# A change to a kernel

A Trainium2 kernel in Tile. Each change is traced through the code before it is run; then its result is given, and at the end why.

## The inputs

The reference program's inputs, by name, type and shape:

~~~text
x: float32 [1, 128, 256]
ctx_768: float32 [1, 12544, 192]
L0_xattn_Wq: float32 [256, 256]
L0_xattn_bq: float32 [256]
L0_xattn_Wk: float32 [192, 256]
L0_xattn_bk: float32 [256]
L0_xattn_Wv: float32 [192, 256]
L0_xattn_bv: float32 [256]
L0_xattn_W1: float32 [256, 512]
L0_xattn_b1: float32 [512]
L0_xattn_W2: float32 [512, 256]
L0_xattn_b2: float32 [256]
L0_attn_c_attn_w: float32 [256, 768]
L0_attn_c_attn_b: float32 [768]
L0_attn_c_proj_w: float32 [256, 256]
L0_attn_c_proj_b: float32 [256]
L0_ffn_Wg: float32 [256, 8]
L0_ffn_bg: float32 [8]
L0_ffn_W1: float32 [8, 256, 1024]
L0_ffn_b1: float32 [8, 1024]
L0_ffn_W2: float32 [8, 1024, 256]
L0_ffn_b2: float32 [8, 256]
L1_xattn_Wq: float32 [256, 1024]
L1_xattn_Wk: float32 [192, 1024]
L1_xattn_Wv: float32 [192, 1024]
L1_xattn_Wo: float32 [1024, 256]
L1_xattn_bo: float32 [256]
L1_attn_W: float32 [256, 256]
L1_ffn_router_kernel_DE: float32 [256, 8]
L1_ffn_kernel_gating_EDF: float32 [8, 256, 512]
L1_ffn_kernel_up_EDF: float32 [8, 256, 512]
L1_ffn_kernel_down_EFD: float32 [8, 512, 256]
~~~

## The kernel

This version passes the check below. Parts that the changes do not touch are left out, as marked.

~~~python
from contextlib import ExitStack, contextmanager
import concourse.bass as bass
import concourse.tile as tile
from concourse import mybir
from concourse.masks import make_identity
from concourse._compat import with_exitstack
F32 = mybir.dt.float32
AF = mybir.ActivationFunctionType
ALU = mybir.AluOpType
AX = mybir.AxisListType
P = 128
D = 256
C = 192
SK = 12544
NH = 16
NE = 8
KB = 512
SB = 1024
RING = 27
EPS = 1e-5
ROW_BV, ROW_XB2, ROW_AV, ROW_PROJ, ROW_BO, ROW_BG = 0, 256, 512, 768, 1024, 1280
ROWS = 1288
COL_BQ, COL_BK, COL_XB1, COL_AQK, COL_B1 = 0, 2, 4, 8, 12
COLS = 76
@with_exitstack
def perceiver(ctx: ExitStack, tc: tile.TileContext, a: dict, out: bass.AP):
    nc = tc.nc
    const = ctx.enter_context(tc.tile_pool(name="const", bufs=1))
    ring = ctx.enter_context(tc.tile_pool(name="ring", bufs=RING))
    xp = ctx.enter_context(tc.tile_pool(name="xp", bufs=2))
    small = ctx.enter_context(tc.tile_pool(name="small", bufs=4))
    banks = {}
    @contextmanager
    def psum_pool(name, w):
        with tc.tile_pool(name=name, bufs=2, space=bass.MemoryType.PSUM) as pool:
            banks["pool"], banks["w"] = pool, w
            yield pool
    def ps_s(name):
        return banks["pool"].tile([P, 2, KB], F32, tag="s", name=name)
    def ps_w(name):
        return banks["pool"].tile([P, KB], F32, tag="w", name=name, bufs=banks["w"])
    def slot(name):
        return ring.tile([P, 2 * KB], F32, tag="p", name=name)
    def slot_weight(name, ap):
        k, n = ap.shape
        t = slot(name)[:, : (k // P) * n].rearrange("p (c n) -> p c n", n=n)
        nc.sync.dma_start(t, ap.rearrange("(c p) n -> p c n", p=P))
        return t
    ps_wide, ps_t, ps_mm = ps_s, ps_w, ps_w
    x = xp.tile([P, D], F32, tag="x", name="x0")
    nc.sync.dma_start(x, a["x"][0])
    def weight(pool, name, ap, tag=None):
        k, n = ap.shape
        t = pool.tile([P, k // P, n], F32, tag=tag or name, name=name)
        nc.sync.dma_start(t, ap.rearrange("(c p) n -> p c n", p=P))
        return t
    def context_weight(pool, name, ap):
        n = ap.shape[1]
        lo = pool.tile([P, n], F32, tag=name + "_lo", name=name + "_lo")
        hi = pool.tile([P, n], F32, tag=name + "_hi", name=name + "_hi")
        nc.sync.dma_start(lo, ap[0:P, :])
        nc.sync.dma_start(hi[0:64, :], ap[P:C, :])
        nc.sync.dma_start(hi[64:P, :], ap[P:C, :])
        return lo, hi
    ident = const.tile([P, P], F32, name="ident")
    make_identity(nc, ident)
    ones = const.tile([P, P], F32, name="ones")
    nc.gpsimd.memset(ones, 1.0)
    headmask = const.tile([P, 8], F32, name="headmask")
# ... lines 70 to 78 left out
    parity = const.tile([P, 2], F32, name="parity")
    for u in range(2):
        nc.vector.tensor_reduce(
            parity[:, u : u + 1], headmask.rearrange("p (i u) -> p u i", u=2)[:, u, :], AX.X, ALU.add
        )
    causal = const.tile([P, P], F32, name="causal")
# ... lines 85 to 89 left out
    rank = const.tile([P, NE], F32, name="rank")
    for e in range(NE):
        nc.gpsimd.memset(rank[:, e : e + 1], float(NE - e))
    eps = const.tile([P, 1], F32, name="eps")
    nc.gpsimd.memset(eps, EPS)
    rows = const.tile([1, ROWS], F32, name="rows")
    cols = const.tile([P, COLS], F32, name="cols")
    nc.sync.dma_start(cols, a["cols"])
    nc.sync.dma_start(rows, a["rows"])
    def add_row(ps, off, n, start=False, rows=rows):
        nc.tensor.matmul(ps, ones[0:1, :], rows[0:1, off : off + n], start=start, stop=True)
    def layernorm(x, name):
        stats = small.tile([P, nc.vector.BN_STATS_DIM], F32, tag="bnst", name=name + "_st")
        nc.vector.bn_stats(stats, x)
        mv = small.tile([P, nc.vector.BN_AGGR_DIM], F32, tag="bnmv", name=name + "_mv")
        nc.vector.bn_aggr(mv, stats)
        std = small.tile([P, 1], F32, tag="std", name=name + "_std")
        nc.scalar.activation(std, mv[:, 1:2], AF.Sqrt, bias=eps)
        rstd = small.tile([P, 1], F32, tag="rstd", name=name + "_rstd")
        nc.vector.reciprocal(rstd, std)
        xn = xp.tile([P, D], F32, tag="xn", name=name)
        nc.vector.tensor_scalar(xn, x, mv[:, 0:1], rstd, ALU.subtract, ALU.mult)
        return xn, transposed(xp, xn, 2, name + "T", tag="xnT")
    def transposed(pool, t, n, name, tag):
        tT = pool.tile([P, n, P], F32, tag=tag, name=name)
        for g in range(0, n, 4):
            m = min(4, n - g)
            pt = ps_t(f"{name}_ps{g}")
            for i in range(m):
                nc.tensor.transpose(pt[:, i * P : (i + 1) * P], t[:, (g + i) * P : (g + i + 1) * P], ident)
            nc.vector.tensor_copy(tT[:, g : g + m, :].rearrange("p c n -> p (c n)"), pt[:, : m * P])
        return tT
    def residual(x, ps, name):
        y = xp.tile([P, D], F32, tag="x", name=name)
        nc.vector.tensor_tensor(y, ps, x, ALU.add)
        return y
    def block_diagonal(pool, qT, chunk, qbd):
        nc.vector.tensor_tensor(
            qbd[:, 8 * chunk : 8 * chunk + 8, :],
            qT.unsqueeze(1).to_broadcast([P, 8, P]),
            headmask.unsqueeze(2).to_broadcast([P, 8, P]),
            ALU.mult,
        )
    def normalised(pool, acc, hd, name):
        rden = small.tile([P, NH], F32, tag="rden", name=name + "_rden")
        nc.vector.reciprocal(rden, acc[:, :, hd])
        o = pool.tile([P, NH, hd], F32, tag="o", name=name)
        nc.vector.tensor_tensor(
            o, acc[:, :, 0:hd], rden.unsqueeze(2).to_broadcast([P, NH, hd]), ALU.mult
        )
        return o.rearrange("p h d -> p (h d)")
    NS = (SK + SB - 1) // SB
    def load_context(pool, name, s, bufs):
        k0 = s * SB
        n = min(SB, SK - k0)
        h = n // 2
        lo = pool.tile([P, SB], F32, tag="ctx_lo", name=name + "_lo", bufs=bufs)
        hi = pool.tile([P, SB // 2], F32, tag="ctx_hi", name=name + "_hi", bufs=bufs)
        nc.sync.dma_start(lo[:, :n], a["ctxT"][0:P, k0 : k0 + n])
        for r in range(2):
            nc.sync.dma_start(
                hi[64 * r : 64 * r + 64, :h], a["ctxT"][P:C, k0 + r * h : k0 + (r + 1) * h]
            )
        return lo, hi, h
    def project_keys(name, wk, cx, j):
        lo, hi, h = cx
        ps = [ps_w(f"{name}_{r}") for r in range(2)]
        js = slice(j * P, (j + 1) * P)
        def tiled():
            for r in range(2):
                rs = slice(64 * r, 64 * r + 64)
                nc.tensor.matmul(ps[r][:, :h], wk[1][rs, js], hi[rs, :h], start=True, stop=False)
        def whole(r):
            nc.tensor.matmul(ps[r][:, :h], wk[0][:, js], lo[:, r * h : (r + 1) * h], start=False, stop=True)
        return ps, tiled, whole
    def project_values(name, wv, cx, j):
        lo, hi, h = cx
        ps = [ps_w(f"{name}_{r}") for r in range(2)]
        js = slice(j * P, (j + 1) * P)
        def tiled():
            for kc in range(h // P):
                ks = slice(kc * P, (kc + 1) * P)
                for r in range(2):
                    rs = slice(64 * r, 64 * r + 64)
                    nc.tensor.matmul(
                        ps[r][:, ks], hi[rs, ks], wv[1][rs, js], start=(kc == 0), stop=False,
                        skip_group_check=True,
                    )
        def whole(r):
            for kc in range(h // P):
                nc.tensor.matmul(
                    ps[r][:, kc * P : (kc + 1) * P], lo[:, r * h + kc * P : r * h + (kc + 1) * P],
                    wv[0][:, js], start=False, stop=True, skip_group_check=True,
                )
        return ps, tiled, whole
    def turned(pt, src):
        m = src.shape[1]
        for i in range(m):
            nc.tensor.transpose(pt[:, i * P : (i + 1) * P], src[:, i, :], ident)
        return pt[:, : m * P].rearrange("p (m q) -> p m q", q=P)
    def spread_column(dst, col):
        nc.tensor.transpose(dst, col.to_broadcast([P, P]), ident)
    def evacuated(i, dst, src):
        if i:
            nc.scalar.copy(dst, src)
        else:
            nc.vector.tensor_copy(dst, src)
    def router(logits, name):
        nmax = small.tile([P, 1], F32, tag="r_nmax", name=name + "_nmax")
        nc.vector.tensor_reduce(nmax, logits, AX.X, ALU.max, negate=True)
        pr = small.tile([P, NE], F32, tag="r_e", name=name + "_e")
        nc.scalar.activation(pr, logits, AF.Exp, bias=nmax)
        tot = small.tile([P, 1], F32, tag="r_tot", name=name + "_tot")
        nc.vector.tensor_reduce(tot, pr, AX.X, ALU.add)
        rtot = small.tile([P, 1], F32, tag="r_rtot", name=name + "_rtot")
        nc.vector.reciprocal(rtot, tot)
        prob = small.tile([P, NE], F32, tag="r_p", name=name + "_p")
        nc.vector.tensor_scalar(prob, pr, rtot, None, ALU.mult)
        best = []
        for i in range(2):
            m = small.tile([P, 1], F32, tag=f"r_m{i}", name=f"{name}_m{i}")
            nc.vector.tensor_reduce(m, prob, AX.X, ALU.max)
            at = small.tile([P, NE], F32, tag=f"r_at{i}", name=f"{name}_at{i}")
            nc.vector.scalar_tensor_tensor(at, prob, m, rank, ALU.is_equal, ALU.mult)
            first = small.tile([P, 1], F32, tag=f"r_first{i}", name=f"{name}_first{i}")
            nc.vector.tensor_reduce(first, at, AX.X, ALU.max)
            oh = small.tile([P, NE], F32, tag=f"r_oh{i}", name=f"{name}_oh{i}")
            nc.vector.tensor_scalar(oh, at, first, None, ALU.is_equal)
            best.append((m, oh))
            if i == 0:
                rest = small.tile([P, NE], F32, tag="r_rest", name=name + "_rest")
# ... lines 221 to 223 left out
    def combined(best, ws, scale, name):
        w = small.tile([P, NE], F32, tag="r_w", name=name + "_w")
        nc.vector.tensor_scalar(w, best[0][1], ws[0], None, ALU.mult)
        w2 = small.tile([P, NE], F32, tag="r_w2", name=name + "_w2")
        nc.vector.scalar_tensor_tensor(w2, best[1][1], ws[1], w, ALU.mult, ALU.add)
        w3 = small.tile([P, NE], F32, tag="r_w3", name=name + "_w3")
        nc.vector.tensor_scalar(w3, w2, scale, None, ALU.mult)
        return w3
    with tc.tile_pool(name="l0w", bufs=1) as lw:
        xwq = slot_weight("xwq", a["L0_xattn_Wq"])
        xwk = context_weight(lw, "xwk", a["L0_xattn_Wk"])
        xwv = context_weight(lw, "xwv", a["L0_xattn_Wv"])
        with psum_pool("ps0", 2) as pp, tc.tile_pool(name="l0x", bufs=1) as work:
            AHEAD, LAG = 4, 13
            NV = 5
            sbs = [(j, s) for j in range(2) for s in range(NS)]
            groups = [(m, g) for m, (j, s) in enumerate(sbs) for g in range(min(SB, SK - s * SB) // 256)]
            per_octet = len(groups) // 2
            first = [t % per_octet % 10 == 0 for t in range(len(groups))]
            last = [t + 1 == len(groups) or first[t + 1] for t in range(len(groups))]
            range_of, start_of = [], []
            for t in range(len(groups)):
                if first[t]:
                    start_of.append(t)
                range_of.append(len(start_of) - 1)
            last_of = [t for t in range(len(groups)) if last[t]]
            kTs, ps, mx, folded, spreads, kept, os, deferred = {}, {}, {}, {}, {}, {}, {}, {}
            vs = [work.tile([P, 8, 152], F32, name=f"x0_v{i}") for i in range(NV)]
            for v in vs:
                nc.gpsimd.memset(v, 1.0)
            NR = len(start_of)
            accs = work.tile([P, NR, 8, 17], F32, name="x0_accs")
            negmax = work.tile([P, NR, 8], F32, name="x0_negmax")
            ctxs = {}
            _, xnT = layernorm(x, "ln0")
            pb = ps_mm("bvb_ps")
            add_row(pb[:, :D], ROW_BV, D, start=True)
            bvb = work.tile([P, D], F32, name="bvb")
            nc.vector.tensor_copy(bvb, pb[:, :D])
            qz = work.tile([P, 2, 2, P], F32, name="x0_qz")
            for j in range(2):
                pq = ps_mm(f"x0_pq{j}")
# ... lines 266 to 269 left out
                qT = work.tile([P, P], F32, tag="qT", name=f"x0_qT{j}", bufs=2)
# ... lines 271 to 275 left out
            def pieces(t):
                if t >= len(groups):
                    return []
                m, g = groups[t]
                j, s = sbs[m]
                if g == 0:
                    ctxs[m] = load_context(work, f"x0_ctx{m}", s, 2)
                    kTs[m] = work.tile([P, SB], F32, tag="kT", name=f"x0_kT{m}", bufs=3)
                lo, hi, h = ctxs[m]
                v = vs[m % NV]
                bias = cols[:, COL_BK + j : COL_BK + j + 1]
                work_of = {"k": ([], [], []), "v": ([], [], [])}
                def keys_out(r, src):
                    nc.vector.tensor_scalar(kTs[m][:, r * h : (r + 1) * h], src[:, :h], bias, None, ALU.add)
                def values_out(r, src):
                    n = h // P
                    nc.vector.tensor_copy(
                        v[:, r * n : (r + 1) * n, 0:136].rearrange("p k (h d) -> p k h d", d=17)[:, :, :, 0:16],
                        src[:, :h].rearrange("p (k h d) -> p k h d", h=8, d=16),
                    )
                def first_half(kind, make, w, evacuate):
                    unit = make(f"x0_{kind}{m}", w, ctxs[m], j)
                    tiled, whole, out = work_of[kind]
                    tiled.append(unit[1])
                    whole.append(lambda: unit[2](0))
                    out.append(lambda: evacuate(0, unit[0][0]))
                    deferred[m, kind] = lambda: unit[2](1), lambda: evacuate(1, unit[0][1])
                def second_half(kind):
                    for part, f in zip(work_of[kind][1:], deferred.pop((m, kind))):
                        part.append(f)
                short = s == NS - 1
                if g == 0:
                    first_half("k", project_keys, xwk, keys_out)
                if g == 1 or short:
                    second_half("k")
                if g == 2 or short:
                    first_half("v", project_values, xwv, values_out)
                if g == 3 or short:
                    second_half("v")
                return [f for kind in "kv" for part in work_of[kind] for f in part]
            def scores(t):
                m, g = groups[t]
                st = [ps_s(f"x0_s{t}_{k}") for k in range(2)]
                for c in range(2):
                    ks = slice((2 * g + c) * P, (2 * g + c + 1) * P)
                    for i in range(4):
                        rs = slice(32 * i, 32 * i + 32)
                        nc.tensor.matmul(
                            st[i // 2][:, i % 2, 256 * c : 256 * c + 256], kTs[m][rs, ks],
                            qz[rs, sbs[m][0]].rearrange("p u q -> p (u q)"), start=True, stop=True,
                        )
                return st
            def keep(t, st):
                b = range_of[t]
                ps[t] = [slot(f"x0_p{t}_{k}") for k in range(2)]
                if t == start_of[b] + 1:
                    mx[b] = work.tile([P, 2, 2, KB], F32, tag="mx", name=f"x0_mx{b}")
                for k in range(2):
                    nc.scalar.copy(ps[t][k], st[k].rearrange("p a n -> p (a n)"))
                    if first[t]:
                        continue
                    m = mx[b][:, 1 - k]
                    old = ps[t - 1][1 - k].rearrange("p (a n) -> p a n", a=2) if t == start_of[b] + 1 else m
                    nc.vector.tensor_tensor(m, st[1 - k], old, ALU.max)
            def fold(b):
                folded[b] = work.tile([P, 2, 2, 256], F32, tag="folded", name=f"x0_folded{b}")
                for k in (1, 0):
                    m = mx[b][:, k].rearrange("p a (c n) -> p a c n", c=2)
                    nc.vector.tensor_tensor(folded[b][:, k], m[:, :, 0], m[:, :, 1], ALU.max)
            def bank_m(name):
                return pp.tile([P, KB], F32, tag="m", name=name, bufs=1)
            def range_maximum(b):
                free = last_of[b] - LAG + 4 >= start_of[b]
                for k in (1, 0):
                    pt = bank_m(f"x0_mt{b}_1") if k and free else ps_w(f"x0_mt{b}_{k}")
                    pt = turned(pt, folded[b][:, k].rearrange("p a (u q) -> p (a u) q", q=P))
                    nc.vector.tensor_reduce(
                        negmax[:, b].rearrange("p (u i) -> p i u", u=2)[:, 2 * k : 2 * k + 2],
                        pt.rearrange("p (a u) q -> p a u q", u=2), AX.X, ALU.max, negate=True,
                    )
            def range_spread(b):
                pbs = [x.rearrange("p (a n) -> p a n", a=2) for x in (ps_w(f"x0_mb{b}"), bank_m(f"x0_m{b}"))]
                kept[b] = pbs[1]
                for k in range(2):
                    for i in range(2):
                        for u in range(2):
                            h = 4 * u + 2 * k + i
                            spread_column(pbs[k][:, i, u * P : (u + 1) * P], negmax[:, b, h : h + 1])
                return pbs
            def range_spread_out(b, pbs):
                spreads[b] = work.tile([P, 3, 256], F32, tag="spread", name=f"x0_spread{b}", bufs=2)
                for k in range(2):
                    n = 2 - k
                    nc.scalar.copy(spreads[b][:, 2 * k : 2 * k + n], pbs[k][:, :n])
            def shares(t):
                return (2, 1) if t + LAG - 1 < len(groups) else (2, 0)
            def shift(engine, t, k, banks, by):
                if banks.stop > banks.start:
                    v = ps[t][k].rearrange("p (a c n) -> p a c n", a=2, c=2)[:, banks]
                    n = banks.stop - banks.start
                    engine.tensor_tensor(v, v, by[:, banks].unsqueeze(2).to_broadcast([P, n, 2, 256]), ALU.add)
            def shifted_gpsimd(t):
                for k in range(2):
                    shift(nc.gpsimd, t, k, slice(0, shares(t)[k]), spreads[range_of[t]][:, 2 * k :])
            def shifted_vector(t):
                shift(nc.vector, t, 1, slice(shares(t)[1], 2), kept[range_of[t]])
            def exponent(t, k):
                nc.scalar.activation(ps[t][k], ps[t][k], AF.Exp)
            def attend(t):
                m, g = groups[t]
                b = range_of[t]
                if first[t]:
                    os[b] = pp.tile([P, KB], F32, tag="o", name=f"x0_o{b}", bufs=1)
                p = ps.pop(t)
                v = vs[m % NV]
                for c in range(2):
                    for u in range(2):
                        for i in range(4):
                            n0 = KB * (i % 2) + 256 * c + P * u
                            nc.tensor.matmul(
                                os[b][32 * i : 32 * i + 32, u * P : (u + 1) * P],
                                v[:, 2 * g + c, 17 * (2 * i + u) : 17 * (2 * i + u) + 32],
                                p[i // 2][:, n0 : n0 + P],
                                start=(first[t] and c == 0 and u == 0), stop=(last[t] and c == 1),
                                skip_group_check=True,
                            )
            def collected(b):
                oT = work.tile([P, 2, P], F32, tag="oT", name=f"x0_oT{b}", bufs=1)
                nc.vector.tensor_copy(oT.rearrange("p u q -> p (u q)"), os.pop(b)[:, 0:256])
                return oT
            def gather(b, oT):
                pt = turned(ps_w(f"x0_ot{b}"), oT)
                nc.vector.tensor_copy(
                    accs[:, b].rearrange("p (u i) d -> p u i d", u=2),
                    pt.rearrange("p u (i d) -> p u i d", i=4)[:, :, :, 0:17],
                )
            with tc.manual_schedule():
                for t in range(AHEAD):
                    for f in pieces(t):
                        f()
                oTs = {}
                for t in range(len(groups) + LAG + 1):
                    e, o = t - LAG + 1, t - LAG
                    e = e if 0 <= e < len(groups) else None
                    o = o if 0 <= o < len(groups) else None
                    st = scores(t) if t < len(groups) else None
                    b = range_of[t - 2] if 2 <= t < len(groups) + 2 and last[t - 2] else None
                    spread = range_spread(b) if b is not None else None
                    if o is not None:
                        attend(o)
                    if e is not None:
                        shifted_gpsimd(e)
                        if first[e]:
                            shifted_vector(e)
                    if t < len(groups):
                        keep(t, st)
                    if b is not None:
                        range_spread_out(b, spread)
                    if e is not None:
                        for k in range(2):
                            exponent(e, k)
                    if 0 <= t - LAG + 2 < len(groups) and not first[t - LAG + 2]:
                        shifted_vector(t - LAG + 2)
                    if 1 <= t < len(groups) + 1 and last[t - 1]:
                        fold(range_of[t - 1])
                        range_maximum(range_of[t - 1])
                    if o is not None and last[o]:
                        oTs[range_of[o]] = collected(range_of[o])
                    for f in pieces(t + AHEAD):
                        f()
                    if t > LAG and last[t - LAG - 1]:
                        b = range_of[t - LAG - 1]
                        gather(b, oTs.pop(b))
                nr = NR // 2
                acc = work.tile([P, 2, 8, 17], F32, name="x0_acc")
                allneg = small.tile([P, 2, 8], F32, tag="allneg", name="x0_allneg")
                by_octet = negmax.rearrange("p (j b) h -> p j b h", j=2)
                nc.vector.tensor_reduce(allneg, by_octet.rearrange("p j b h -> p j h b"), AX.X, ALU.min)
                fall = work.tile([P, 2, nr, 8], F32, name="x0_fall")
                nc.vector.tensor_tensor(
                    fall, allneg.unsqueeze(2).to_broadcast([P, 2, nr, 8]), by_octet, ALU.subtract
                )
                nc.scalar.activation(fall, fall, AF.Exp)
                nc.vector.tensor_tensor(
                    accs, accs, fall.rearrange("p j b h -> p (j b) h").unsqueeze(3).to_broadcast([P, NR, 8, 17]),
                    ALU.mult,
                )
                for j in range(2):
                    nc.vector.tensor_reduce(
                        acc[:, j].rearrange("p h d -> p (h d)"),
                        accs[:, j * nr : (j + 1) * nr].rearrange("p b h d -> p (h d) b"), AX.X, ALU.add,
                    )
            xw1 = slot_weight("xw1", a["L0_xattn_W1"])
# ... lines 469 to 472 left out
            for j in range(2):
                rden = small.tile([P, 8], F32, tag="rden", name=f"x0_rden{j}")
# ... lines 475 to 491 left out
            for f in range(4):
                nc.vector.tensor_scalar(
                    hT[:, f, :], ph[:, f * P : (f + 1) * P], cols[:, COL_XB1 + f : COL_XB1 + f + 1], 0.0,
                    ALU.add, ALU.max,
                )
            py = ps_mm("x0_py")
# ... lines 498 to 502 left out
        with tc.tile_pool(name="l0a", bufs=1) as work:
            _, xnT = layernorm(x, "ln1")
            qbd = work.tile([P, NH, P], F32, tag="qbd", name="a0_qbd")
            kT = work.tile([P, 2, P], F32, name="a0_kT")
            for j in range(4):
# ... lines 508 to 513 left out
                if j < 2:
                    qT = work.tile([P, P], F32, tag="qT", name=f"a0_qT{j}", bufs=2)
                    nc.vector.tensor_scalar(qT, pq[:, :P], b, 0.25, ALU.add, ALU.mult)
                    block_diagonal(work, qT, j, qbd)
                else:
                    nc.scalar.activation(kT[:, j - 2, :], pq[:, :P], AF.Identity, bias=b)
            pv = ps_mm("a0_pv")
# ... lines 521 to 523 left out
            v = work.tile([P, NH, 17], F32, name="a0_v")
            nc.gpsimd.memset(v[:, :, 16:17], 1.0)
            nc.vector.tensor_copy(v[:, :, 0:16], pv[:, :D].rearrange("p (h d) -> p h d", d=16))
            acc = work.tile([P, NH, 17], F32, name="a0_acc")
            for g in range(2):
                st = ps_wide(f"a0_s{g}").rearrange("p a (b n) -> p (a b) n", n=P)
                for e in range(8):
                    nc.tensor.matmul(st[:, e, :], qbd[:, 8 * g + e, :], kT[:, g, :], start=True, stop=True)
                sm = work.tile([P, 8, P], F32, tag="sm", name=f"a0_sm{g}", bufs=2)
                nc.vector.tensor_tensor(sm, st, causal.unsqueeze(1).to_broadcast([P, 8, P]), ALU.add)
                nmax = small.tile([P, 8], F32, tag="a_nmax", name=f"a0_nmax{g}")
                nc.vector.tensor_reduce(nmax, sm, AX.X, ALU.max, negate=True)
                sh = work.tile([P, 8, P], F32, tag="sh", name=f"a0_sh{g}", bufs=2)
                nc.vector.tensor_tensor(sh, sm, nmax.unsqueeze(2).to_broadcast([P, 8, P]), ALU.add)
                p = work.tile([P, 8, P], F32, tag="ap", name=f"a0_p{g}", bufs=2)
# ... lines 539 to 541 left out
                for e in range(8):
                    nc.tensor.matmul(
                        av[:, e * 17 : (e + 1) * 17], pT[:, e, :], v[:, 8 * g + e, :], start=True, stop=True
                    )
                nc.vector.tensor_copy(
# ... lines 547 to 555 left out
    lw = ctx.enter_context(tc.tile_pool(name="l1w", bufs=1))
# ... lines 557 to 559 left out
    with tc.tile_pool(name="l0f", bufs=2) as work:
# ... lines 561 to 563 left out
        _, xnT = layernorm(x, "ln2")
# ... lines 565 to 569 left out
        den = small.tile([P, 1], F32, tag="den", name="f0_den")
        nc.vector.tensor_scalar(den, best[0][0], best[1][0], 1e-6, ALU.add, ALU.add)
        rden = small.tile([P, 1], F32, tag="rden1", name="f0_rden")
        nc.vector.reciprocal(rden, den)
        we = combined(best, (best[0][0], best[1][0]), rden, "f0")
        for e in range(NE):
            w1 = [slot_weight(f"f0_w1_{e}_{c}", a["L0_ffn_W1"][e, c * P : (c + 1) * P]) for c in range(2)]
            w2 = [slot_weight(f"f0_w2_{e}_{c}", a["L0_ffn_W2"][e, c * 512 : (c + 1) * 512]) for c in range(2)]
            st = ps_wide(f"f0_h{e}").rearrange("p a (b n) -> p (a b) n", n=P)
            for f in range(8):
                for c in range(2):
                    nc.tensor.matmul(
                        st[:, f, :], w1[c][:, 0, f * P : (f + 1) * P], xnT[:, c, :], start=(c == 0), stop=(c == 1)
                    )
            hb = work.tile([P, 8, P], F32, tag="hb", name=f"f0_hb{e}")
            b1 = cols[:, COL_B1 + 8 * e : COL_B1 + 8 * e + 8]
            nc.vector.tensor_tensor(hb, st, b1.unsqueeze(2).to_broadcast([P, 8, P]), ALU.add)
            hT = work.tile([P, 8, P], F32, tag="hT", name=f"f0_hT{e}")
            nc.scalar.activation(hT, hb, AF.Gelu_apprx_tanh)
# ... lines 589 to 592 left out
            y = xp.tile([P, D], F32, tag="x", name=f"x3_{e}")
            nc.vector.scalar_tensor_tensor(y, py[:, :D], we[:, e : e + 1], x, ALU.mult, ALU.add)
            x = y
    with tc.tile_pool(name="l1x", bufs=1) as work:
        ywk = context_weight(work, "ywk", a["L1_xattn_Wk"])
        ywv = context_weight(work, "ywv", a["L1_xattn_Wv"])
        PASSES, LAG = NH // 2, NS + 1
        periods = [(j, s) for j in range(PASSES) for s in range(NS)]
        NP = len(periods)
        ctxs, kTs, vs, ps, mx, sums, spreads, os = {}, {}, {}, {}, {}, {}, {}, {}
        folded, negm = {}, {}
        _, xnT = layernorm(x, "ln3")
        ywq = [slot_weight(f"ywq{c}", a["L1_xattn_Wq"][c * P : (c + 1) * P]) for c in range(2)]
        qT = work.tile([P, 8, P], F32, name="x1_qT")
# ... lines 607 to 618 left out
        oT = work.tile([P, 8, P], F32, name="x1_oT")
        def tiles_of(s):
            n = min(SB, SK - s * SB) // P
            return [(0, 4), (4, 4)] if n == 8 else [(0, n)]
        def context(t):
            ctxs[t] = load_context(work, f"x1_ctx{t}", (t + 1) % NS, 2)
        def keys(t):
            j, s = periods[t]
            kTs[t] = work.tile([P, SB], F32, tag="kT", name=f"x1_kT{t}", bufs=2)
# ... lines 628 to 630 left out
            def out(r):
                dst = kTs[t][:, r * h : (r + 1) * h]
                if r:
                    nc.scalar.copy(dst, pk[r][:, :h])
                else:
                    nc.vector.tensor_copy(dst, pk[r][:, :h])
            return tiled, whole, out
        def values(t):
            j, s = periods[t]
            vs[t] = work.tile([P, 8, P], F32, tag="v", name=f"x1_v{t}", bufs=3)
            cx = ctxs[t + LAG - 2]
            n = cx[2] // P
            pv, tiled, whole = project_values(f"x1_v{t}", ywv, cx, j)
            def out(r):
                nc.scalar.copy(
                    vs[t][:, r * n : (r + 1) * n, :].rearrange("p k d -> p (k d)"), pv[r][:, : n * P]
                )
            return tiled, whole, out
        def scores(t):
            j, s = periods[t]
            sts = []
            for i, (c0, n) in enumerate(tiles_of(s)):
                st = ps_s(f"x1_s{t}_{i}")
                for c in range(n):
                    ks = slice((c0 + c) * P, (c0 + c + 1) * P)
                    for u in range(2):
                        rs = slice(64 * u, 64 * u + 64)
                        nc.tensor.matmul(
                            st[:, u, c * P : (c + 1) * P], kTs[t][rs, ks], qT[rs, j, :], start=True, stop=True
                        )
                sts.append(st[:, :, : n * P])
            return sts
        def scores_kept(p, n):
            return p.rearrange("p (a n) -> p a n", a=2)[:, :, : n * P]
        def keep(t, sts, between=None):
            j, s = periods[t]
            ps[t] = [slot(f"x1_p{t}_{i}") for i in range(len(sts))]
            if s == 0:
                mx[j] = work.tile([P, 2, KB], F32, tag="mx", name=f"x1_mx{j}")
            def copy(i):
                nc.scalar.copy(scores_kept(ps[t][i], sts[i].shape[2] // P), sts[i])
            def maximum(i):
                n = sts[i].shape[2] // P
                if s == 0 and i == 0:
                    return
                old = scores_kept(ps[t][0], 4) if s == 0 else mx[j][:, :, : n * P]
                nc.vector.tensor_tensor(mx[j][:, :, : n * P], sts[i], old, ALU.max)
            copy(0)
            if between is not None:
                between()
            if len(sts) == 2:
                maximum(1)
                copy(1)
            maximum(0)
        def fold(j):
            folded[j] = work.tile([P, 2, P], F32, tag="folded", name=f"x1_folded{j}")
            nc.vector.tensor_reduce(folded[j], mx[j].rearrange("p a (c q) -> p a q c", q=P), AX.X, ALU.max)
        def pass_maximum(j):
            pt = turned(ps_w(f"x1_mt{j}"), folded[j])
            negm[j] = small.tile([P, 2], F32, tag="negm", name=f"x1_negm{j}")
            nc.vector.tensor_reduce(negm[j], pt, AX.X, ALU.max, negate=True)
        def pass_spread(j):
            spreads[j] = work.tile([P, 2, P], F32, tag="spread", name=f"x1_spread{j}", bufs=2)
            pb = ps_w(f"x1_mb{j}")
            for u in range(2):
                spread_column(pb[:, u * P : (u + 1) * P], negm[j][:, u : u + 1])
            nc.scalar.copy(spreads[j].rearrange("p u q -> p (u q)"), pb[:, : 2 * P])
        def shifted(t):
            j, s = periods[t]
            for p, (c0, n) in zip(ps[t], tiles_of(s)):
                v = p.rearrange("p (a c q) -> p a c q", a=2, q=P)[:, :, :n, :]
                engine = nc.gpsimd if j < PASSES - 1 else nc.vector
                engine.tensor_tensor(
                    v, v, spreads[j].unsqueeze(2).to_broadcast([P, 2, n, P]), ALU.add
                )
        def exponents(t):
            j, s = periods[t]
            for p, (c0, n) in zip(ps[t], tiles_of(s)):
                v = scores_kept(p, n)
                nc.scalar.activation(v, v, AF.Exp)
        def attend(t):
            j, s = periods[t]
            o = ps_w(f"x1_o{t}")
            total = sum(n for c0, n in tiles_of(s))
            for p, (c0, n) in zip(ps[t], tiles_of(s)):
                for c in range(n):
                    for u in range(2):
                        us = slice(64 * u, 64 * u + 64)
                        n0 = KB * u + c * P
                        nc.tensor.matmul(
                            o[us, 0:P], vs[t][:, c0 + c, us], p[:, n0 : n0 + P], start=(c0 + c == 0),
                            stop=(c0 + c == total - 1), skip_group_check=True,
                        )
            return o
        def added(t, i):
            j, s = periods[t]
            tiles = tiles_of(s)
            if i >= len(tiles):
                return
            p, n = ps[t][i], tiles[i][1]
            if j == PASSES - 1:
                if s == 0 and i == 0:
                    sums[j] = work.tile([P, 2, KB], F32, tag="wide", name=f"x1_sums{t}")
                    return
                dst = sums[j][:, :, : n * P]
                old = scores_kept(ps[t][0], 4) if s == 0 else dst
                nc.vector.tensor_tensor(dst, scores_kept(p, n), old, ALU.add)
                return
            v = p.rearrange("p (a c q) -> p a q c", a=2, q=P)[:, :, :, :n]
            part = work.tile([P, 2, P], F32, tag="part", name=f"x1_part{t}_{i}", bufs=3)
            nc.vector.tensor_reduce(part, v, AX.X, ALU.add)
            if s == 0 and i == 0:
                sums[j] = part
                return
            total = work.tile([P, 2, P], F32, tag="sums", name=f"x1_sums{t}_{i}", bufs=2)
            nc.gpsimd.tensor_tensor(total, sums[j], part, ALU.add)
            sums[j] = total
        def attended(t, o):
            j, s = periods[t]
            if s == 0:
                os[j] = work.tile([P, P], F32, tag="o", name=f"x1_oacc{j}", bufs=2)
                nc.vector.tensor_copy(os[j], o[:, 0:P])
            else:
                nc.vector.tensor_tensor(os[j], o[:, 0:P], os[j], ALU.add)
        def pass_end(j):
            pd = ps_w(f"x1_den{j}")
            n = sums[j].shape[2] // P
            for c in range(n):
                for u in range(2):
                    nc.tensor.matmul(
                        pd[64 * u : 64 * u + 64, 0:P], ones[:, 0:64], sums[j][:, u, c * P : (c + 1) * P],
                        start=(c == 0), stop=(c == n - 1), skip_group_check=True,
                    )
            nc.vector.reciprocal(pd[:, 0:P], pd[:, 0:P])
            nc.vector.tensor_tensor(oT[:, j, :], os[j], pd[:, 0:P], ALU.mult)
        with tc.manual_schedule():
            context(-1)
# ... lines 768 to 771 left out
            for r in range(2):
                evict(r)
            for t in range(NP + LAG):
                before, live = t - LAG, t < NP
                e = before + 1
                end = live and periods[t][1] == NS - 1
                o = attend(before) if 0 <= before else None
                if 0 < t <= NP and periods[t - 1][1] == NS - 1:
                    pass_spread(periods[t - 1][0])
                if t + 1 < NP or 0 <= e + 1 < NP:
                    context(t)
                k = keys(t + 1) if t + 1 < NP else None
                v = values(e + 1) if 0 <= e + 1 < NP else None
                if k and not v:
                    k[0]()
                    k[1](0)
                    k[1](1)
                    k[2](0)
                    k[2](1)
                sts = scores(t) if live else None
                if v:
                    if k:
                        k[0]()
                    v[0]()
                if 0 <= e < NP and periods[e][1] == 0:
                    shifted(e)
                if 0 <= e + 1 < NP and periods[e + 1][1]:
                    shifted(e + 1)
                late = 0 <= e < NP and periods[e][1] < 2
                if 0 <= e < NP and not late:
                    exponents(e)
                if o is not None:
                    added(before, 0)
                    if not end:
                        added(before, 1)
                    attended(before, o)
                short = k and v and periods[t + 1][1] == NS - 1
                def evicted():
                    k[2](1)
                    for r in range(2):
                        v[2](r)
# ... lines 813 to 816 left out
                if live:
                    keep(t, sts, evicted if short else None)
                if end:
                    fold(periods[t][0])
                if late:
                    exponents(e)
                if short:
                    k[2](0)
                elif k and v:
                    for r in range(2):
                        k[1](r)
# ... lines 828 to 844 left out
        py = ps_mm("x1_py")
# ... lines 846 to 849 left out
    with tc.tile_pool(name="l1a", bufs=1) as work:
# ... lines 851 to 854 left out
        wsum = work.tile([P, D], F32, name="a1_wsum")
        nc.scalar.copy(wsum, pc[:, :D])
        ps = ps_mm("a1_ps")
        for c in range(2):
            nc.tensor.matmul(ps[:, :P], xnT[:, c, :], xnT[:, c, :], start=(c == 0), stop=(c == 1))
        nmax = small.tile([P, 1], F32, tag="s_nmax", name="a1_nmax")
        nc.vector.tensor_reduce(nmax, ps[:, :P], AX.X, ALU.max, negate=True)
        nb = small.tile([P, 1], F32, tag="s_nb", name="a1_nb")
        nc.vector.tensor_scalar(nb, nmax, 1.0 / 16.0, None, ALU.mult)
        ex = work.tile([P, P], F32, name="a1_e")
        nc.scalar.activation(ex, ps[:, :P], AF.Exp, bias=nb, scale=1.0 / 16.0)
        tot = small.tile([P, 1], F32, tag="s_tot", name="a1_tot")
        nc.vector.tensor_reduce(tot, ex, AX.X, ALU.add)
        rtot = small.tile([P, 1], F32, tag="s_rtot", name="a1_rtot")
        nc.vector.reciprocal(rtot, tot)
        pr = work.tile([P, P], F32, name="a1_p")
        nc.vector.tensor_scalar(pr, ex, rtot, None, ALU.mult)
        vac = work.tile([P, P], F32, name="a1_vac")
        nc.vector.scalar_tensor_tensor(vac, pr, 0.01, pr, ALU.is_lt, ALU.mult)
        vs = small.tile([P, 1], F32, tag="s_vs", name="a1_vs")
        nc.vector.tensor_reduce(vs, vac, AX.X, ALU.add)
        sp = work.tile([P, P], F32, name="a1_sp")
        nc.vector.tensor_tensor(sp, pr, vac, ALU.subtract)
        ss = small.tile([P, 1], F32, tag="s_ss", name="a1_ss")
        nc.vector.tensor_reduce(ss, sp, AX.X, ALU.add)
        ss1 = small.tile([P, 1], F32, tag="s_ss1", name="a1_ss1")
        nc.vector.tensor_scalar(ss1, ss, 1e-9, None, ALU.add)
        rs = small.tile([P, 1], F32, tag="s_rs", name="a1_rs")
        nc.vector.reciprocal(rs, ss1)
        spn = work.tile([P, P], F32, name="a1_spn")
# ... lines 885 to 889 left out
        vs1 = small.tile([P, 1], F32, tag="s_vs1", name="a1_vs1")
        nc.vector.tensor_scalar(vs1, vs, 0.01, None, ALU.mult)
        y = xp.tile([P, D], F32, tag="x", name="x5")
        nc.vector.scalar_tensor_tensor(y, wsum, vs1, x, ALU.mult, ALU.add)
        x = y
    with tc.tile_pool(name="l1f", bufs=2) as work:
        _, xnT = layernorm(x, "ln5")
# ... lines 897 to 900 left out
        dif = small.tile([P, 1], F32, tag="dif", name="f1_dif")
        nc.vector.tensor_tensor(dif, best[1][0], best[0][0], ALU.subtract)
        e2 = small.tile([P, 1], F32, tag="e2", name="f1_e2")
        nc.scalar.activation(e2, dif, AF.Exp)
        den = small.tile([P, 1], F32, tag="den", name="f1_den")
        nc.vector.tensor_scalar(den, e2, 1.0, None, ALU.add)
        rden = small.tile([P, 1], F32, tag="rden1", name="f1_rden")
        nc.vector.reciprocal(rden, den)
        we = combined(best, (1.0, e2), rden, "f1")
        for e in range(NE):
# ... lines 911 to 920 left out
            act = work.tile([P, 512], F32, tag="act", name=f"f1_act{e}")
            nc.scalar.activation(act, st[:, 0, :], AF.Silu)
            fuse = work.tile([P, 4, P], F32, tag="fuse", name=f"f1_fuse{e}")
# ... lines 924 to 927 left out
            y = xp.tile([P, D], F32, tag="x", name=f"x6_{e}")
# ... lines 929 to 931 left out
_AS_GIVEN = [
# ... lines 933 to 937 left out
def kernel(**inputs):
# ... lines 939 to 962 left out
    for name, v in lay.items():
        v = np.ascontiguousarray(v)
        arrays[f"in_{name}_dram"] = v
        aps[name] = nc.dram_tensor(
            f"in_{name}_dram", v.shape, mybir.dt.from_np(v.dtype), kind="ExternalInput"
        ).ap()
    out = nc.dram_tensor("out_0_dram", (1, P, D), F32, kind="ExternalOutput").ap()
# ... lines 970 to 974 left out
~~~

## The check

Each version is built for the chip and then run in the instruction-level simulator with its race detector on. The run must end, and the outputs must be finite and agree with the reference within bounds. A version can fail by a data race, a semaphore race, a deadlock, NaN or inf, wrong values, a read of memory that it has not written, or a refusal by the build. The simulator fills memory that was never written with NaN and refuses most reads of bytes that still belong to an earlier tile. Tile gives a tile its slot at its first write; tiles of one tag take their slots in the order in which the code first writes them, while other ready work may be reordered; a deadlock over slots is found when the kernel is built.

## Change 1, to the kernel above

~~~diff
--- before.py
+++ after.py
@@ -16,7 +16,7 @@
 NE = 8
 KB = 512
 SB = 1024
-RING = 27
+RING = 28
 EPS = 1e-5
 ROW_BV, ROW_XB2, ROW_AV, ROW_PROJ, ROW_BO, ROW_BG = 0, 256, 512, 768, 1024, 1280
 ROWS = 1288
@@ -247,7 +247,7 @@
                     start_of.append(t)
                 range_of.append(len(start_of) - 1)
             last_of = [t for t in range(len(groups)) if last[t]]
-            kTs, ps, mx, folded, spreads, kept, os, deferred = {}, {}, {}, {}, {}, {}, {}, {}
+            kTs, ps, mx, spreads, kept, os, deferred = {}, {}, {}, {}, {}, {}, {}
             vs = [work.tile([P, 8, 152], F32, name=f"x0_v{i}") for i in range(NV)]
             for v in vs:
                 nc.gpsimd.memset(v, 1.0)
@@ -336,26 +336,34 @@
                         continue
                     m = mx[b][:, 1 - k]
                     old = ps[t - 1][1 - k].rearrange("p (a n) -> p a n", a=2) if t == start_of[b] + 1 else m
-                    nc.vector.tensor_tensor(m, st[1 - k], old, ALU.max)
+                    if b:
+                        nc.vector.tensor_tensor(m, st[1 - k], old, ALU.max)
+                if b == 0 and not first[t]:
+                    for k in range(2):
+                        m = mx[b][:, k]
+                        new, old = (ps[i][k].rearrange("p (a n) -> p a n", a=2) for i in (t, t - 1))
+                        nc.vector.tensor_tensor(m, new, old if t == 1 else m, ALU.max)
             def fold(b):
-                folded[b] = work.tile([P, 2, 2, 256], F32, tag="folded", name=f"x0_folded{b}")
                 for k in (1, 0):
                     m = mx[b][:, k].rearrange("p a (c n) -> p a c n", c=2)
-                    nc.vector.tensor_tensor(folded[b][:, k], m[:, :, 0], m[:, :, 1], ALU.max)
+                    nc.vector.tensor_tensor(m[:, :, 0], m[:, :, 0], m[:, :, 1], ALU.max)
             def bank_m(name):
                 return pp.tile([P, KB], F32, tag="m", name=name, bufs=1)
             def range_maximum(b):
-                free = last_of[b] - LAG + 4 >= start_of[b]
                 for k in (1, 0):
+                    free = last_of[b] + 1 - LAG + 2 >= start_of[b] - 1
                     pt = bank_m(f"x0_mt{b}_1") if k and free else ps_w(f"x0_mt{b}_{k}")
-                    pt = turned(pt, folded[b][:, k].rearrange("p a (u q) -> p (a u) q", q=P))
+                    for a in range(2):
+                        for u in range(2):
+                            n0 = (2 * a + u) * P
+                            nc.tensor.transpose(pt[:, n0 : n0 + P], mx[b][:, k, a, u * P : (u + 1) * P], ident)
                     nc.vector.tensor_reduce(
                         negmax[:, b].rearrange("p (u i) -> p i u", u=2)[:, 2 * k : 2 * k + 2],
-                        pt.rearrange("p (a u) q -> p a u q", u=2), AX.X, ALU.max, negate=True,
+                        pt.rearrange("p (a u q) -> p a u q", a=2, u=2), AX.X, ALU.max, negate=True,
                     )
             def range_spread(b):
                 pbs = [x.rearrange("p (a n) -> p a n", a=2) for x in (ps_w(f"x0_mb{b}"), bank_m(f"x0_m{b}"))]
-                kept[b] = pbs[1]
+                kept[b] = pbs
                 for k in range(2):
                     for i in range(2):
                         for u in range(2):
@@ -368,6 +376,8 @@
                     n = 2 - k
                     nc.scalar.copy(spreads[b][:, 2 * k : 2 * k + n], pbs[k][:, :n])
             def shares(t):
+                if range_of[t] == NR - 1:
+                    return 1, 0
                 return (2, 1) if t + LAG - 1 < len(groups) else (2, 0)
             def shift(engine, t, k, banks, by):
                 if banks.stop > banks.start:
@@ -378,7 +388,8 @@
                 for k in range(2):
                     shift(nc.gpsimd, t, k, slice(0, shares(t)[k]), spreads[range_of[t]][:, 2 * k :])
             def shifted_vector(t):
-                shift(nc.vector, t, 1, slice(shares(t)[1], 2), kept[range_of[t]])
+                for k in range(2):
+                    shift(nc.vector, t, k, slice(shares(t)[k], 2), kept[range_of[t]][k])
             def exponent(t, k):
                 nc.scalar.activation(ps[t][k], ps[t][k], AF.Exp)
             def attend(t):
@@ -414,38 +425,45 @@
                     for f in pieces(t):
                         f()
                 oTs = {}
+                spread_at = {max(l + 2, l0 + LAG - 2): b for b, (l0, l) in enumerate(zip(start_of, last_of))}
                 for t in range(len(groups) + LAG + 1):
                     e, o = t - LAG + 1, t - LAG
                     e = e if 0 <= e < len(groups) else None
                     o = o if 0 <= o < len(groups) else None
                     st = scores(t) if t < len(groups) else None
-                    b = range_of[t - 2] if 2 <= t < len(groups) + 2 and last[t - 2] else None
+                    ended = range_of[t - 1] if 1 <= t < len(groups) + 1 and last[t - 1] else None
+                    b = spread_at.get(t)
                     spread = range_spread(b) if b is not None else None
-                    if o is not None:
-                        attend(o)
                     if e is not None:
                         shifted_gpsimd(e)
                         if first[e]:
                             shifted_vector(e)
                     if t < len(groups):
                         keep(t, st)
-                    if b is not None:
+                    if spread:
                         range_spread_out(b, spread)
                     if e is not None:
                         for k in range(2):
                             exponent(e, k)
+                    if ended is not None:
+                        fold(ended)
                     if 0 <= t - LAG + 2 < len(groups) and not first[t - LAG + 2]:
                         shifted_vector(t - LAG + 2)
-                    if 1 <= t < len(groups) + 1 and last[t - 1]:
-                        fold(range_of[t - 1])
-                        range_maximum(range_of[t - 1])
-                    if o is not None and last[o]:
-                        oTs[range_of[o]] = collected(range_of[o])
-                    for f in pieces(t + AHEAD):
+                    ahead = pieces(t + AHEAD)
+                    same = o is not None and ahead and groups[t + AHEAD][0] % NV == groups[o][0] % NV
+                    for f in () if same else ahead:
                         f()
+                    if o is not None:
+                        attend(o)
+                        if last[o]:
+                            oTs[range_of[o]] = collected(range_of[o])
+                    for f in ahead if same else ():
+                        f()
+                    if ended is not None:
+                        range_maximum(ended)
                     if t > LAG and last[t - LAG - 1]:
-                        b = range_of[t - LAG - 1]
-                        gather(b, oTs.pop(b))
+                        g = range_of[t - LAG - 1]
+                        gather(g, oTs.pop(g))
                 nr = NR // 2
                 acc = work.tile([P, 2, 8, 17], F32, name="x0_acc")
                 allneg = small.tile([P, 2, 8], F32, tag="allneg", name="x0_allneg")
~~~

### Trace

1. The hunks in order.
   - `RING` goes from 27 to 28: tag "p", 4096 B a slot.
   - The dict `folded` is removed.
   - `keep` takes the maximum of range 0 from the SBUF copies `ps`. Other ranges still read the PSUM scores.
   - `fold` writes in place into `mx[b]`, and the "folded" tile goes.
   - `range_maximum` has a new `free` test for bank "m" and transposes straight from `mx`.
   - `kept[b]` becomes both spread banks, a "w" tile and the "m" tile.
   - `shares` returns (1, 0) in the last range.
   - `shifted_vector` loops over both k.
   - In the main loop `spread_at` sets the spread time, `attend` moves behind `keep`, `pieces` runs before or after `attend`, and `range_maximum` moves behind `pieces`.

2. Constants. NS = 13, with 12 blocks of four groups and one of one, so 49 groups an octet and 98 in all. Ranges start at 0, 10, 20, 30, 40, 49, 59, 69, 79, 89 and end at 9, 19, 29, 39, 48, 58, 68, 78, 88, 97. NR = 10. Ranges 4 and 9 hold nine groups, the others ten.

3. Ring. Does `keep(t)` find two slots now that `attend(t - 13)` is issued after it? Live at that write are groups t-13 to t, fourteen groups, 28 slots. At t = 13 all 28 are in use if `xwq` has left its slot, and its readers are the query projections before the loop. At t = 14 the pair of group 0 is needed, and `attend(0)` was issued at t = 13. RING = 28 is exact, and every slot wait points to earlier code.

4. Range 0 in `keep`. At t = 0 `first` holds and no maximum runs. At t = 1 `mx[0]` is made, and each k writes max(`ps[1][k]`, `ps[0][k]`) in shape [128, 2, 512]. From t = 2 `old if t == 1 else m` selects `m`, which t = 1 wrote. `ps[0]` is not exponentiated until iteration 12, so raw scores are read. In later ranges the guarded old instruction is unchanged.

5. Fold in place. `m[:, :, 0]` is both output and first input at identical addresses; `m[:, :, 1]` is the other half. This is a two-source operation, so the two-port split that the Trainium skill warns of on its VectorE page, for a single-source copy with partial overlap, does not apply. Fold runs at t = last + 1, after `keep(last)`.

6. Lifetime of `mx`. The tag has one buffer, and the last readers are now the PE transposes at t = last + 1. The next `mx` is first written at start + 1, which is last + 2. At t = 10 the transposes read `mx[0]`, at t = 11 `mx[1]` is written. Order holds. The transposes put (a, u) at column (2a + u)·128, and `"p (a u q) -> p a u q"` reads it back alike, giving the same `negmax` columns as the former `folded` view.

7. Bank "m" with one buffer. Can `range_maximum` ask for it while `kept[b-1][1]` still has readers further down? `free` reduces to last - start >= 9, true for ten-group ranges only. Range 1: the call is at t = 20; the last reader of `kept[0]` is `shifted_vector(9)` at t = 9 + 11 = 20, written above it in that iteration. Range 4: the call is at t = 49, but `shifted_vector(39)` comes at 50; `free` is false and "w" is used. Range 5: call at 59, last reader `shifted_vector(48)` at 59, above it. Range 9: call at 98, reader of group 88 at 99, not free. The spreads of ranges 4 and 9 need "m" at 51 and 100, after 50 and 99. Every request follows its releases.

8. Spread time. `max(l + 2, l0 + 11)` is l0 + 11 for every range, and the keys are distinct. The first consumer is `shifted_gpsimd(l0)` at l0 + 12, together with `shifted_vector(l0)` and `shifted_vector(l0 + 1)`. `negmax` is written at l0 + 10 or l0 + 9. `spreads` and `kept` exist in time, and t = 100 lies within the 112 trips.

9. Coverage of the shift. Middle groups have (2, 1): GpSimd takes k = 0 whole and k = 1 bank 0; VectorE gets an empty slice for k = 0 and bank 1 for k = 1. Groups 86 to 88 have (2, 0), so VectorE takes all of k = 1. In the last range (1, 0) gives GpSimd bank 0 of k = 0 and VectorE the other three. Each element is shifted once, before `exponent` at t0 + 12. Each VectorE shift has one PSUM input and one SBUF input, which is legal; GpSimd reads only SBUF, `ps` and `spreads`.

10. Tag "w", two buffers. Can a tile held across an iteration starve another? A key or value pair leaves its second half held after g = 0 or 2. At t = 49 `pieces(53)` is g = 0 of m = 14, so one is held, and `range_maximum(4)` takes two "w" tiles in turn, the first drained by its reduce before the second is needed. One free slot from the pool suffices. At a spread the other slot is free, and `range_spread_out` drains it before `pieces` asks for two. Range 9 holds `kept[9][0]` from 100 to 108; `pieces` ended at t = 93, `gather` of range 8 at 102 takes the other slot, and that of range 9 comes at 111. ScalarE and VectorE both read `kept[9][0]`, an order Tile enforces within a tensor.

11. Value buffers. Does a value write overtake an attend that is now later? The distance is 17 groups. Within an octet (m + 5, 0) meets (m, 3), and writes start at g = 2, so all reads are past. Across octets, m = 8: second half of m' = 13 at group 52, t = 48, o = 35 = (8, 3). `same` is true, so `attend` runs first. The short block m' = 12, group 48, t = 44, meets o = 31 = (7, 3); again `same`. Block 25 at t = 93 meets o = 80 = (20, 3); `same`. The guard covers each tie.

12. Trips at the ends. At t >= 94 `ahead` is an empty list, so `groups[t + AHEAD]` is never indexed. `attend`, `collected` and the single "o" bank close a range before the next opens one iteration later.

13. Space. In the first phase 4096 B of ring replaces the 4096 B "folded" tile. Later phases grow by 4 KiB; the l1w tiles are left out, so no total can be formed. The printed l1x tiles come to about 73 KiB, against about 78 KiB for l0w and l0x.

14. Forecast. No fault is found. The riskiest access is the reuse of bank "m" by `range_maximum` while the kept spread is being read; it is closed by `free = last_of[b] + 1 - LAG + 2 >= start_of[b] - 1`, with `shifted_vector` placed above. The residual doubt is space in the second attention phase. A pass is expected.

Verdict before the run: it passes the check (chance of passing: 87 in 100).

### Result

The version passed the check. It also gave the right result on a Trainium2 chip.

## Why change 1 passed

A near version deadlocked:

~~~text
DeadlockException: Deadlock detected!
Tile x0_ctx16_lo_2725 (needed by I-2727, InstDMACopy from kernel.py::148) is waiting for a slot of tag 'ctx_lo' of pool 'l0x' (bufs=2); all of that tag's slots are held by x0_ctx14_lo_2326, x0_ctx15_lo_2538.
Tile x0_mx5_2368 (needed by I-2370, InstTensorTensor from kernel.py::340) is waiting for a slot of tag 'mx' of pool 'l0x' (bufs=1); all of that tag's slots are held by x0_mx4_1936.
If the tiles on a line above must be live at the same time, raise bufs= for their tag or give some of them another tag.
  line 988, in kernel: with tile.TileContext(nc) as tc:
~~~

From that version to this one:

~~~diff
--- before.py
+++ after.py
@@ -352,5 +352,6 @@
             def range_maximum(b):
                 for k in (1, 0):
-                    pt = bank_m(f"x0_mt{b}_1") if k and b < NR - 1 else ps_w(f"x0_mt{b}_{k}")
+                    free = last_of[b] + 1 - LAG + 2 >= start_of[b] - 1
+                    pt = bank_m(f"x0_mt{b}_1") if k and free else ps_w(f"x0_mt{b}_{k}")
                     for a in range(2):
                         for u in range(2):
@@ -425,6 +426,5 @@
                         f()
                 oTs = {}
-                turned_at = {max(l + 1, l0 + LAG - 3): b for b, (l0, l) in enumerate(zip(start_of, last_of))}
-                turned_at = {(t if b < NR - 1 else last_of[b] + 1): b for t, b in turned_at.items()}
+                spread_at = {max(l + 2, l0 + LAG - 2): b for b, (l0, l) in enumerate(zip(start_of, last_of))}
                 for t in range(len(groups) + LAG + 1):
                     e, o = t - LAG + 1, t - LAG
@@ -432,6 +432,7 @@
                     o = o if 0 <= o < len(groups) else None
                     st = scores(t) if t < len(groups) else None
-                    b = turned_at.get(t - 1)
-                    spread = range_spread(b) if b is not None and b < NR - 1 else None
+                    ended = range_of[t - 1] if 1 <= t < len(groups) + 1 and last[t - 1] else None
+                    b = spread_at.get(t)
+                    spread = range_spread(b) if b is not None else None
                     if e is not None:
                         shifted_gpsimd(e)
@@ -445,9 +446,11 @@
                         for k in range(2):
                             exponent(e, k)
-                    if t in turned_at and last_of[turned_at[t]] + 1 == t:
-                        fold(turned_at[t])
+                    if ended is not None:
+                        fold(ended)
                     if 0 <= t - LAG + 2 < len(groups) and not first[t - LAG + 2]:
                         shifted_vector(t - LAG + 2)
-                    for f in pieces(t + AHEAD):
+                    ahead = pieces(t + AHEAD)
+                    same = o is not None and ahead and groups[t + AHEAD][0] % NV == groups[o][0] % NV
+                    for f in () if same else ahead:
                         f()
                     if o is not None:
@@ -455,14 +458,11 @@
                         if last[o]:
                             oTs[range_of[o]] = collected(range_of[o])
-                    if t in turned_at:
-                        if last_of[turned_at[t]] + 1 < t:
-                            fold(turned_at[t])
-                        range_maximum(turned_at[t])
+                    for f in ahead if same else ():
+                        f()
+                    if ended is not None:
+                        range_maximum(ended)
                     if t > LAG and last[t - LAG - 1]:
                         g = range_of[t - LAG - 1]
                         gather(g, oTs.pop(g))
-                    if b == NR - 1:
-                        spread = range_spread(b)
-                        range_spread_out(b, spread)
                 nr = NR // 2
                 acc = work.tile([P, 2, 8, 17], F32, name="x0_acc")
~~~

The tightest place is tag `mx`, which has one buffer. Its tile for range b must be read for the last time before range b+1 first writes its own, at `if t == start_of[b] + 1`. In this version `ended` makes `fold` and `range_maximum` run at last + 1, and the next `mx` is written at last + 2. For range 4 (groups 40 to 48) that is 49 against 50.

The near version used `max(l + 1, l0 + LAG - 3)`, which gives max(49, 50) = 50 for range 4. Its `fold(4)` stood under `if last_of[turned_at[t]] + 1 < t`, behind `attend`, and so after `keep(50)` had asked for `mx[5]`. The message names this: `x0_mx5_2368` waits while `x0_mx4_1936` holds the slot. Ten-group ranges gave l + 1 there, and range 9 was set to `last_of[b] + 1`, so only range 4 was late. The `ctx_lo` line is likely a consequence, loads stuck behind the blocked work.

Turning at 49 puts bank "m" at risk, since `shifted_vector(39)` reads `kept[3]` at 50. The `free` test sends range 4 to "w" instead.

The rule, that a slot frees only after its holder's last reader, comes from Tile and the message.

The trace in hindsight. The forecast was right. Step 6 decided it: transposes of `mx` at last + 1, the next write at last + 2; it works t = 10 and 11, and its formula gives 49 and 50 for range 4, where the near version failed. Step 7 closes the bank that turning at 49 exposes, and step 11 the value buffers.



Step 13 formed no total because the l1w tiles are left out; the pass settles that doubt about space. The near version has `pieces` ahead of `attend` without the `same` guard, so by the code block 13's second half would be written at t = 48 before `attend(35)` read it; that is not run, as the deadlock left no program.

To carry over. When a change moves the last read of a one-buffer tile in a loop of unequal ranges, compute for the shortest range the trip of that read and the trip of the next tile's first write, and their order within a shared trip.
